# A change to a kernel

A Trainium2 kernel in raw Bass. Each change is traced through the code before it is run; then its result is given, and at the end why.

## The inputs

From the reference program:

~~~python
kernel_name = 'mk_gnn_resnorm_d2_gnn_r8_7746ac'
_drawn_inputs = setup_inputs
def setup_inputs(seed: int=0):
    np.random.seed(seed)
    _w = jnp.asarray
    def _rec_inputs():
        import jax
        import jax.numpy as jnp
        _gk = jax.random.key(seed)
        x = -0.0002117 + 1 * jax.random.normal(jax.random.fold_in(_gk, 1), (12500, 256), jnp.float32)
        src = jax.random.randint(jax.random.fold_in(_gk, 2), (200000,), 0, 12500, jnp.int32)
        dst = jax.random.randint(jax.random.fold_in(_gk, 3), (200000,), 0, 12500, jnp.int32)
        _o = jnp.argsort(dst, stable=True)
        src = src[_o]
        dst = dst[_o]
        return (x, src, dst)
    x, src, dst = _rec_inputs()
    def _L0_gnn_setup():
        import jax, jax.numpy as jnp
        import numpy as np
        N, D_DIM, K, R = (12500, 256, 4, 16)
        E_RAND = 200000
        ETA, LAM, C = (0.5, 0.1, 0.5)
        key = jax.random.key(seed)
        k1, k2, k3, k4 = jax.random.split(key, 4)
        Z = jax.random.normal(k1, (N, D_DIM), jnp.float32)
        U = jax.random.normal(k2, (K, D_DIM, R), jnp.float32) / np.float32(np.sqrt(D_DIM))
        Dmat = jax.random.normal(k3, (D_DIM, D_DIM), jnp.float32) / np.float32(np.sqrt(D_DIM))
        head_w = jnp.ones((K,), jnp.float32) / K
        rnd = jax.random.randint(k4, (2, E_RAND), 0, N)
        loops = jnp.stack([jnp.arange(N), jnp.arange(N)])
        edge_index = jnp.concatenate([rnd, loops], axis=1)
        return {'Z': Z, 'U': U, 'Dmat': Dmat, 'head_w': head_w, 'edge_index': edge_index}
    _L0_gnn_all = _L0_gnn_setup()
    _L0_gnn_in = {k: v for k, v in _L0_gnn_all.items() if k in ('U', 'Dmat', 'head_w')}
    del _L0_gnn_all
    def _L1_gnn_setup():
        import jax, jax.numpy as jnp
        import numpy as np
        N, IN_CH, HEADS, OUT_CH, E = (6250, 256, 4, 64, 100000)
        key = jax.random.key(seed)
        k1, k2, k3, k4, k5 = jax.random.split(key, 5)
        x = jax.random.normal(k1, (N, IN_CH), dtype=jnp.float32)
        edge_index = jax.random.randint(k2, (2, E), 0, N, dtype=jnp.int64)
        bw = float(np.sqrt(6.0 / (IN_CH + HEADS * OUT_CH)))
        ba = float(np.sqrt(6.0 / (HEADS + OUT_CH)))
        weight = jax.random.uniform(k3, (IN_CH, HEADS * OUT_CH), jnp.float32, -bw, bw)
        attn_l = jax.random.uniform(k4, (HEADS, OUT_CH), jnp.float32, -ba, ba)
        attn_r = jax.random.uniform(k5, (HEADS, OUT_CH), jnp.float32, -ba, ba)
        return {'x': x, 'edge_index': edge_index, 'weight': weight, 'attn_l': attn_l, 'attn_r': attn_r}
    _L1_gnn_all = _L1_gnn_setup()
    _L1_gnn_in = {k: v for k, v in _L1_gnn_all.items() if k in ('weight', 'attn_l', 'attn_r')}
    del _L1_gnn_all
    return {'x': x, 'src': src, 'dst': dst, 'L0_gnn_U': _L0_gnn_in['U'], 'L0_gnn_Dmat': _L0_gnn_in['Dmat'], 'L0_gnn_head_w': _L0_gnn_in['head_w'], 'L1_gnn_weight': _L1_gnn_in['weight'], 'L1_gnn_attn_l': _L1_gnn_in['attn_l'], 'L1_gnn_attn_r': _L1_gnn_in['attn_r']}
def setup_inputs(seed=0):
    import zlib
    import numpy as np
    out = dict(_drawn_inputs(seed))
    spreads = {'L0_gnn_head_w': (0.25, 0.6)}
    factors = {'L0_gnn_U': 2.913}
    for name, (base, spread) in spreads.items():
        noise = np.random.default_rng([zlib.crc32(name.encode()), seed]).standard_normal(out[name].shape)
        drawn = base * np.exp(spread * noise) if base else spread * noise
        out[name] = jnp.asarray(drawn.astype(out[name].dtype))
    for name, factor in factors.items():
        out[name] = (out[name] * factor).astype(out[name].dtype)
    return out
~~~

## The kernel

This version passes the check below. Parts that the changes do not touch are left out, as marked.

~~~python
from contextlib import ExitStack
import numpy as np
import concourse.bass as bass
from concourse import mybir
from concourse.alu_op_type import AluOpType as ALU
F32 = mybir.dt.float32
I32 = mybir.dt.int32
BF16 = mybir.dt.bfloat16
ACT = mybir.ActivationFunctionType
AX_X = mybir.AxisListType.X
P = 128
N = 12500
E = 200000
D = 256
DC = D // P
K, R = 4, 16
KR = K * R
H, O = 4, 64
HO = H * O
NT = -(-N // P)
ET = -(-E // P)
LASTN = N - (NT - 1) * P
B = 32
S = -(-(ET + NT) // P) * P
SG = S // P
NB = S // B
G = 8
NG = B // G
Q = 4
NSPARE = 4
ZP = 3
AW = KR + K
XW = HO + H
WW = XW + H
NEG = -1e30
PAD = P * (NT + 2)
ETA, LAM, EPS = 0.5, 0.1, 1e-5
T7 = 7
NG7 = NT // T7
HALVES = ((0, 4), (4, T7))
YT = 2
NY = NT // YT
ADDED_BY_PE = (0, 2, 4, 6)
YB = 4
XB = 6
L1_GROUPS = tuple((n, min(n + 7, NT - 7)) for n in range(0, NT - 7, 7)) + ((NT - 7, NT - 3), (NT - 3, NT))
NL1 = len(L1_GROUPS)
SCAN_PARTS = tuple((c, min(c + 6, AW)) for c in range(0, AW, 6))
assert NT % YT == 0 and NY == NB - 3 and G == 2 * Q
assert NG7 // 2 == 7 and NT % (2 * T7) == 0 and S % (2 * B) == 0 and ET + NT <= S and E % P in (0, 64)
def spread(ap, axis, n):
    shape = list(ap.shape)
    shape[axis] = n
    return ap.broadcast_to(shape)
class Count:
    def __init__(self):
        self.base, self.n, self.i, self.per = 0, 0, None, 0
    def loop(self, i, per):
        self.base, self.n, self.i, self.per = self.base + self.n, 0, i, per
    def end(self, trips):
        assert self.n == self.per, (self.n, self.per)
        self.base, self.n, self.i, self.per = self.base + self.per * trips, 0, None, 0
    def next(self):
        self.n += 1
        return self.base + self.n + (self.i * self.per if self.i is not None else 0)
def program(nc, x, src, dst, u, dmat, head_w, weight, attn_l, attn_r, out):
    ctx = ExitStack()
    with ctx:
        def sb(name, shape, dt=F32):
            return ctx.enter_context(nc.sbuf_tensor(name, shape, dt))
        def sem(name):
            return ctx.enter_context(nc.semaphore(name))
        dst_rows = nc.dram_tensor("dst_rows", (S, P), I32).ap()
        src_rows = nc.dram_tensor("src_rows", (S, P), I32).ap()
        reset_rows = nc.dram_tensor("reset_rows", (S, P), F32).ap()
        z_table = nc.dram_tensor("z_table", (NT * P, KR), F32).ap()
        xmz_table = nc.dram_tensor("xmz_table", (NT * P, D), F32).ap()
        x1_table = nc.dram_tensor("x1_table", (NT * P, D), F32).ap()
        arena = sb("arena", [P, NT * D])
        at = [0]
        def part(width):
            a = arena[:, at[0]:at[0] + width]
            at[0] += width
            assert at[0] <= NT * D
            return a
# ... lines 86 to 94 left out
        sums = part(AW * (B + 1)).rearrange("p (c j) -> p c j", c=AW)
# ... lines 96 to 106 left out
        acc = sb("acc", [P, NT + 1 + NSPARE, AW])
# ... lines 108 to 119 left out
        arow = tspace[32:33, :]
# ... lines 121 to 157 left out
        keepf = xin_flat[:, 0:AW * (B + 1)].rearrange("p (c j) -> p c j", c=AW)
        xat = [AW * (B + 1)]
        def xpart(width):
            a = xin_flat[:, xat[0]:xat[0] + width]
            xat[0] += width
            assert xat[0] <= 2 * T7 * D
            return a
        prod = xpart(G * KR).rearrange("p (j c) -> p j c", j=G)
        fwd0, fwd, rev0, rev, xexp, eexp = [xpart(P) for _ in range(6)]
        xTb_flat = xTb[:, :, :, :].rearrange("p h t d -> p (h t d)")
        state = xTb_flat[:, 0:AW * (B + 1)].rearrange("p (c j) -> p c j", c=AW)
        yat = AW * (B + 1)
        resets = xTb_flat[:, yat:yat + 2 * (P + 1)].rearrange("p (h e) -> p h e", h=2)
        yat += 2 * (P + 1)
        logits = xTb_flat[:, yat:yat + 2 * P].rearrange("p (h q) -> p h q", h=2)
        dspace = sb("dspace", [P, 2, YT, D])
        dm, gs = dspace[:, 0], dspace[:, 1]
        gT = dspace[:, :, :, :].rearrange("p h t d -> p h (t d)")
        ur = sb("ur", [P, DC, K, R])
        wur = sb("wur", [P, DC, K, R])
        wx = sb("wx", [P, DC, WW])
        attn = sb("attn", [1, 2 * HO])
# ... lines 180 to 197 left out
        psum = [ctx.enter_context(nc.psum_tensor(f"bank{i}", [P, 512], F32)) for i in range(8)]
# ... lines 199 to 210 left out
        v_step = sem("v_step")
# ... lines 212 to 225 left out
        heads_ready, heads_row = sem("heads_ready"), sem("heads_row")
        back_ready, back_col = sem("back_ready"), sem("back_col")
        x_ready, e_ready, ratio_ready, et_ready = sem("x_ready"), sem("e_ready"), sem("ratio_ready"), sem("et_ready")
        z_parts, scale_ready = sem("z_parts"), sem("scale_ready")
        weighted, hi_ready, rest_ready, mid_ready, parts_ready = (
            sem("weighted"), sem("hi_ready"), sem("rest_ready"), sem("mid_ready"), sem("parts_ready"))
        sums_ps, sums_copied, keep_ready, scan_done, state_stored = (
            sem("sums_ps"), sem("sums_copied"), sem("keep_ready"), sem("scan_done"), sem("state_stored"))
        keeprow_ready = sem("keeprow_ready")
        resets_in = [sem(f"resets_in{h}") for h in range(2)]
        xe_in, x_last_in, xe_ps, xe_copied = sem("xe_in"), sem("x_last_in"), sem("xe_ps"), sem("xe_copied")
        xmz_ps, xmz_copied, xmz_out = sem("xmz_ps"), sem("xmz_copied"), sem("xmz_out")
        xmz_in = [sem(f"xmz_in{i}") for i in range(XB)]
        x2_in = [sem(f"x2_in{i}") for i in range(NG7)]
        rec_ready, agn_ready, aT_ps, aT_ready, y_ps, y_summed, y_added = (
            sem("rec_ready"), sem("agn_ready"), sem("aT_ps"), sem("aT_ready"), sem("y_ps"), sem("y_summed"), sem("y_added"))
        var_ready, rstd_ready, nb_ready, x1_ready = sem("var_ready"), sem("rstd_ready"), sem("nb_ready"), sem("x1_ready")
        table_out = sem("table_out")
        rows_in = [[sem(f"rows_in{h}{t}") for t in range(T7)] for h in range(2)]
# ... lines 245 to 247 left out
            sem("var2_ready"), sem("rstd2_ready"), sem("nb2_ready"), sem("out_ready"))
        out_sent = [sem(f"out_sent{i}") for i in range(2)]
        FULL = E // P
        HALF = E - FULL * P
        G12 = (SG - 1) * P
        def rows_of(table, t, n):
            return table[bass.ds(t * P, n * P), :].rearrange("(t p) c -> p t c", p=P)
        def summed_by_dve(n):
            return sum(t % T7 not in ADDED_BY_PE for t in range(n + 1))
        block = ctx.enter_context(nc.Block())
        @block.sync
        def _(sp):
            sp.wait_ge(pads_set, 1)
            for e, tile in ((dst, dst_sb), (src, src_sb)):
                sp.dma_start(tile[:, 0:SG - 1, :], e[0:G12 * P].rearrange("(g p e) -> p g e", p=P, e=P)).then_inc(edges_in, 16)
                sp.dma_start(tile[0:FULL - G12, SG - 1, :], e[G12 * P:FULL * P].rearrange("(p e) -> p e", e=P)).then_inc(edges_in, 16)
                sp.dma_start(tile[FULL - G12:FULL - G12 + 1, SG - 1, 0:HALF], e[FULL * P:E].rearrange("(p e) -> p e", p=1)).then_inc(edges_in, 16)
            for c in range(DC):
                sp.dma_start(ur[:, c, :, :], u[:, c * P:(c + 1) * P, :].rearrange("k p r -> p k r")).then_inc(u_in, 16)
            def load_x(buf, g, signal):
                if type(g) is int and g == NG7 - 1:
                    sp.dma_start(xin[:, buf, 0:T7 - 1, :], rows_of(x, g * T7, T7 - 1)).then_inc(signal[buf], 16)
                    sp.dma_start(xin[0:LASTN, buf, T7 - 1, :], x[N - LASTN:N, :]).then_inc(signal[buf], 16)
                else:
                    sp.dma_start(xin[:, buf, :, :], rows_of(x, g * T7, T7)).then_inc(signal[buf], 16)
# ... lines 273 to 282 left out
            def next_x(g, h):
                sp.wait_ge(xt_ps, T7 * (g + 1))
                load_x(h, g + 2, x_in)
            def z_to_table(g):
                sp.wait_ge(zf_copied, 2 * (g + 1))
                sp.dma_start(rows_of(z_table, g * T7, T7), zf[:, bass.ds(g * T7, T7), :]).then_inc(z_out, 16)
            next_x(0, 0)
            next_x(1, 1)
# ... lines 291 to 303 left out
            def load_resets(b, h):
                sp.dma_start(resets[:, h, 0:P], spread(reset_rows[bass.ds(b * B, B), :].rearrange("j (a e) -> j a e", a=1), 1, K)
                             ).then_inc(resets_in[h], 16)
# ... lines 307 to 309 left out
            def load_tiles(n):
                if type(n) is int and n == NY - 1:
                    sp.dma_start(dspace[0:LASTN, 0, YT - 1, :], x[N - LASTN:N, :]).then_inc(x_last_in, 16)
                    sp.wait_ge(x_last_in, 16)
                    sp.dma_start(dspace[:, 0, 0:YT - 1, :], rows_of(x, n * YT, YT - 1)).then_inc(xe_in, 16)
                else:
                    sp.dma_start(dspace[:, 0, :, :], rows_of(x, n * YT, YT)).then_inc(xe_in, 16)
            def turn(b, h, store, load):
                sp.wait_ge(x_ready, b - 1)
                load_resets(b, h)
                if store:
                    sp.wait_ge(xmz_copied, b - 1)
                    sp.dma_start(rows_of(xmz_table, (b - 2) * YT, YT), xmz.rearrange("p (t d) -> p t d", t=YT)).then_inc(xmz_out, 16)
                if load:
                    load_tiles(b - 1)
# ... lines 325 to 331 left out
            def load_rows(g):
                if g == NG7 - 1:
                    sp.dma_start(x1[:, g * T7:NT - 1, :], rows_of(x, g * T7, T7 - 1)).then_inc(x2_in[g], 16)
                    sp.dma_start(x1[0:LASTN, NT - 1, :], x[N - LASTN:N, :]).then_inc(x2_in[g], 16)
                else:
                    sp.dma_start(x1[:, g * T7:(g + 1) * T7, :], rows_of(x, g * T7, T7)).then_inc(x2_in[g], 16)
            def load_xmz(g):
                sp.dma_start(xmz_buf[g % XB], rows_of(xmz_table, g * T7, T7)).then_inc(xmz_in[g % XB], 16)
            sp.wait_ge(zd_ready, NG * NB)
            sp.wait_ge(logits_ready, NB)
            for g in range(5):
                load_rows(g)
            sp.wait_ge(xmz_out, 16 * NY)
            sp.wait_ge(sums_ps, (B // Q) * NB)
            for g in range(2):
                load_xmz(g)
            sp.wait_ge(parts_ready, NG * NB)
            for g in range(5, 8):
                load_rows(g)
            sp.wait_ge(scan_done, NB)
            for g in range(2, 4):
                load_xmz(g)
            for g in range(8, NG7):
                load_rows(g)
            sp.wait_ge(state_stored, S)
            for g in range(4, XB):
                load_xmz(g)
            for g in range(NG7):
                if g + XB < NG7:
                    sp.wait_ge(y_added, (g + 1) * T7)
                    load_xmz(g + XB)
                sp.wait_ge(x1_ready, (g + 1) * T7)
                sp.dma_start(rows_of(x1_table, g * T7, T7), x1[:, g * T7:(g + 1) * T7, :]).then_inc(table_out, 16)
            for g, (n0, n1) in enumerate(L1_GROUPS):
# ... lines 366 to 374 left out
        def _(pool):
            nc.gpsimd.iota(iota_i[:, :], [[1, P]], base=0, channel_multiplier=0).then_inc(iotas, 1)
            nc.gpsimd.iota(stepno_i[:, :], [[P, SG]], base=0, channel_multiplier=1).then_inc(iotas, 1)
            pool.wait_ge(iotas, 2)
            nc.gpsimd.iota(arow, [[0, S // NSPARE], [1, NSPARE]], base=NT + 1, channel_multiplier=0).then_inc(iotas, 1)
            pool.wait_ge(walk_ready, 1)
            pool.wait_ge(rows_out, 32)
            for table, tile in ((dst_rows, dst_step), (src_rows, src_step)):
                for g in range(SG):
                    pool.indirect_dma_start(tile[:, g, :], None, table,
                                            bass.IndirectOffsetOnAxis(ap=istep_i[:, g:g + 1], axis=0)).then_inc(tiles_gathered, 16)
            pool.wait_ge(z_out, 16 * NG7)
            def gather_block(h, free):
                for g in range(NG):
                    if free is not None:
                        pool.wait_ge(parts_ready, free + g + 1)
                        nc.gpsimd.nop(nofuse=True)
                    for j in range(g * G, (g + 1) * G):
                        pool.indirect_dma_start(zs[:, h, j, 0:KR], None, z_table,
                                                bass.IndirectOffsetOnAxis(ap=sidx[:, h, j:j + 1], axis=0)).then_inc(gathered[h][g], 16)
            for b in range(2):
                pool.wait_ge(idx_ready, b + 1)
                gather_block(b, None)
            with nc.gpsimd.Fori(1, NB // 2) as i:
                for h in range(2):
                    pool.wait_ge(idx_ready, 2 * i + h + 1)
                    nc.gpsimd.nop(nofuse=True)
                    gather_block(h, (2 * i + h - 2) * NG)
            b = NB - 2
            pool.wait_ge(scan_done, b + 1)
            pool.wait_ge(state_stored, B * b)
            for g in range(NG):
                _, tiles = nc.values_load_multi_w_load_instructions(
                    arow[0:1, b * B + g * G:b * B + (g + 1) * G], engines=[mybir.EngineType.Pool], min_val=0, max_val=NT + NSPARE,
                    skip_runtime_bounds_check_because="the vector engine has clamped the node tile")
                for u in range(g * G, (g + 1) * G):
                    if u >= NSPARE:
                        pool.wait_ge(state_stored, B * b + u - NSPARE + 1)
                    nc.gpsimd.tensor_copy(acc[:, bass.ds(tiles[u % G], 1), :].rearrange("p a c -> p (a c)"), state[:, :, 1 + u]
                                          ).then_inc(state_stored, 1)
            for g in range(NG7):
                pool.wait_ge(rec_ready, 1 if g < 2 else 2)
                a = acc[:, g * T7:(g + 1) * T7, 0:KR].rearrange("p t (k r) -> p t k r", r=R)
                nc.gpsimd.tensor_tensor(a, a, spread(rec[:, g * T7:(g + 1) * T7, :].rearrange("p t (k a) -> p t k a", a=1), 3, R),
                                        ALU.mult).then_inc(agn_ready, 1)
            pool.wait_ge(table_out, 16 * NG7)
            for n in range(NT):
                h, t = n // T7 % 2, n % T7
                if n >= 2 * T7:
                    pool.wait_ge(gT_ps, n - 2 * T7 + 1)
                pool.indirect_dma_start(xin[:, h, t, :], None, x1_table,
                                        bass.IndirectOffsetOnAxis(ap=src1[:, n:n + 1], axis=0)).then_inc(rows_in[h][t], 16)
                pool.indirect_dma_start(xTb[:, h, t, :], None, x1_table,
                                        bass.IndirectOffsetOnAxis(ap=dst1[:, n:n + 1], axis=0)).then_inc(rows_in[h][t], 16)
        @block.vector
        def _(dve):
            vn = Count()
            PERIOD_STEPS = 3 + 9 + 3
            V = nc.vector
# ... lines 434 to 587 left out
            for s in range(2):
                for half in range(2):
                    ts = slice(half * NT // 2, (half + 1) * NT // 2)
                    dve.wait_ge(z_parts, 2 * s + half + 1)
                    to = zf[:, ts, :] if s == 0 else z3[:, ts, ZP - 1, :]
                    V.tensor_tensor(to, zf[:, ts, :], z3[:, ts, s, :], ALU.subtract).then_inc(z_rest, 1)
            def copy_indices(b, h):
                V.tensor_copy(didx[:, h, :], dslot[:, bass.ds(b * B, B)]).then_inc(v_step, 1)
                dve.wait_ge(v_step, vn.next())
            def make_onehot(b, h, g, reused):
                if reused and g == 0:
                    dve.wait_ge(sums_ps, (b - 1) * (B // Q))
                for j in range(g * G, (g + 1) * G):
                    last = V.tensor_scalar(onehot[:, h, j, :], iota_b[:, :], didx[:, h, j:j + 1], None, ALU.is_equal)
                last.then_inc(onehot_ready, 1)
            def head_products(b, h, g, uses):
                dve.wait_ge(zd_ready, NG * b + g + 1)
                dve.wait_ge(gathered[h][g], 16 * G * uses)
                V.tensor_tensor(prod[:, :, :], zs[:, h, g * G:(g + 1) * G, 0:KR],
                                zd_ps[g % 2][:, :].rearrange("p (j c) -> p j c", j=G), ALU.mult).then_inc(zd_used, 1)
                dve.wait_ge(zd_used, NG * b + g + 1)
                last = V.tensor_reduce(logits[:, h, g * G * K:(g + 1) * G * K], prod[:, :, :].rearrange("p j (k r) -> p (j k) r", r=R),
                                       AX_X, ALU.add)
                if g == NG - 1:
                    last.then_inc(logits_ready, 1)
                else:
                    last.then_inc(v_step, 1)
                    dve.wait_ge(v_step, vn.next())
            def copy_next_indices(b, h):
                V.tensor_copy(sidx[:, h, :], sslot[:, bass.ds(b * B, B)]).then_inc(idx_ready, 1)
            def by_head(row, k):
                return row.rearrange("a (j k) -> a j k", k=K)[:, :, k]
            def scan_steps(b, first, last=False):
                dve.wait_ge(keep_ready, b + 1)
                for c0, c1, r in ((0, KR, R), (KR, AW, 1)):
                    k1 = keepf[:, c0:c1, 1].rearrange("p (k r) -> p k r", r=r)
                    f = fac[:, :].rearrange("p (k a) -> p k a", a=1)
                    scaled = V.scalar_tensor_tensor(k1, spread(f, 2, r) if r > 1 else f, 1.0, k1, ALU.add, ALU.mult)
                scaled.then_inc(v_step, 1)
                dve.wait_ge(v_step, vn.next())
                dve.wait_ge(sums_copied, (b + 1) * (B // Q))
                if not first:
                    dve.wait_ge(state_stored, B * b)
                for c0, c1 in SCAN_PARTS:
                    part_done = V.tensor_tensor_scan(state[:, c0:c1, :].rearrange("p c j -> p (c j)"), keepf[:, c0:c1, :].rearrange("p c j -> p (c j)"),
                                                     sums[:, c0:c1, :].rearrange("p c j -> p (c j)"), 0.0, ALU.mult, ALU.add)
                part_done.then_inc(scan_done, 1)
                if not last:
                    dve.wait_ge(scan_done, b + 1)
                    V.tensor_copy(sums[:, :, 0], state[:, :, B]).then_inc(v_step, 1)
                    dve.wait_ge(v_step, vn.next())
            def period(b, h, uses, reused=True, more_idx=True, more=True):
                first = type(b) is int and b == 0
                rs = resets[:, h, :]
                rs_rev = rs[:, P:0:-1]
                def next_onehot(g):
                    if more:
                        make_onehot(b + 1, 1 - h, g, reused)
                for g in range(NG):
                    if not more and g == NG - 1:
                        scan_steps(b - 1, False)
                    head_products(b, h, g, uses)
                if more_idx:
                    copy_next_indices(b + 2, h)
                dve.wait_ge(resets_in[h], 16 * uses)
                V.tensor_reduce(inmin[:, :], rs[:, 1:P], AX_X, ALU.min)
                dve.wait_ge(lt_ready, b + 1)
                V.tensor_tensor_scan(fwd0, rs[:, 0:P], mid_ps[:, 0:P], NEG, ALU.add, ALU.max).then_inc(ends_ready, 1)
                if more:
                    copy_indices(b + 1, 1 - h)
# ... lines 658 to 662 left out
                V.tensor_tensor(rmin[0:1, :], rows[0:1, 1, :], rows[0:1, 2, :], ALU.min)
                V.tensor_tensor(rnext[0:1, 0:P - K], rows[0:1, 1, 0:P - K], rows[0:1, 2, K:P], ALU.add).then_inc(v_step, 1)
                dve.wait_ge(v_step, vn.next())
                for k in range(K):
# ... lines 667 to 672 left out
                dve.wait_ge(v_step, vn.next())
                V.tensor_tensor_scan(fwd, rs[:, 0:P], mid_ps[:, 0:P], ccol[:, :], ALU.add, ALU.max).then_inc(v_step, 1)
                dve.wait_ge(v_step, vn.next())
                V.tensor_tensor_scan(rev0[:, ::-1], rs_rev, fwd[:, ::-1], NEG, ALU.add, ALU.max).then_inc(heads_ready, 1)
                next_onehot(2)
                dve.wait_ge(heads_row, b + 1)
# ... lines 679 to 690 left out
                dve.wait_ge(v_step, vn.next())
                V.tensor_tensor_scan(rev[:, ::-1], rs_rev, fwd[:, ::-1], dcol[:, :], ALU.add, ALU.max).then_inc(v_step, 1)
                dve.wait_ge(v_step, vn.next())
                V.tensor_tensor(xexp, mid_ps[:, 0:P], rev, ALU.subtract).then_inc(x_ready, 1)
                if not first and more:
                    scan_steps(b - 1, type(b) is int and b == 1)
                dve.wait_ge(et_ready, b + 1)
                V.tensor_copy(zs[:, h, :, KR:AW], mid_ps[:, 0:P].rearrange("p (j k) -> p j k", k=K)).then_inc(weights_read, 1)
                dve.wait_ge(weights_read, b + 1)
                for g in range(NG):
                    z = zs[:, h, g * G:(g + 1) * G, 0:KR].rearrange("p j (k r) -> p j k r", r=R)
                    w = spread(zs[:, h, g * G:(g + 1) * G, KR:AW].rearrange("p j (k a) -> p j k a", a=1), 3, R)
                    V.tensor_tensor(z, z, w, ALU.mult).then_inc(weighted, 1)
                dve.wait_ge(scale_ready, b + 1)
                V.tensor_scalar(fac[:, :], row_ps[:, 386:386 + K], 1.0, first_col[:, h:h + 1], ALU.subtract, ALU.mult).then_inc(v_step, 1)
                dve.wait_ge(v_step, vn.next())
                for s, rounded, left in ((0, hi_ready, rest_ready), (1, mid_ready, parts_ready)):
                    for g in range(NG):
                        js = slice(g * G, (g + 1) * G)
                        dve.wait_ge(rounded, NG * b + g + 1)
                        V.tensor_tensor(zs[:, h, js, :] if s == 0 else wparts[:, js, ZP - 1, :], zs[:, h, js, :], wparts[:, js, s, :],
                                        ALU.subtract).then_inc(left, 1)
# ... lines 713 to 715 left out
            period(0, 0, 1, reused=False)
            period(1, 1, 1)
            with nc.vector.Fori(1, NB // 2 - 1) as i:
                vn.loop(i - 1, 2 * PERIOD_STEPS)
                for h in range(2):
                    period(2 * i + h, h, i + 1)
                vn.end(NB // 2 - 2)
            period(NB - 2, 0, NB // 2, more_idx=False)
            period(NB - 1, 1, NB // 2, more_idx=False, more=False)
            scan_steps(NB - 1, False, last=True)
            dve.wait_ge(state_stored, S)
            dve.wait_ge(xmz_out, 16 * NY)
            for t0, t1 in ((0, 2 * T7), (2 * T7, NT)):
                V.tensor_scalar(rec[:, t0:t1, :], acc[:, t0:t1, KR:AW], 1e-16, None, ALU.add).then_inc(v_step, 1)
                dve.wait_ge(v_step, vn.next())
                V.reciprocal(rec[:, t0:t1, :], rec[:, t0:t1, :]).then_inc(rec_ready, 1)
            def inverse_variance(h, m, ready):
                V.tensor_scalar(rstd[:, h, 0:m, 2], mv[:, h, 0:m, 1], EPS, None, ALU.add).then_inc(v_step, 1)
                dve.wait_ge(v_step, vn.next())
                V.reciprocal(rstd[:, h, 0:m, 2], rstd[:, h, 0:m, 2]).then_inc(ready, 1)
            def norm_bias(h, m, g, rooted, ready):
                dve.wait_ge(rooted, g + 1)
                V.scalar_tensor_tensor(rstd[:, h, 0:m, 1], mv[:, h, 0:m, 0], -1.0, rstd[:, h, 0:m, 0], ALU.mult, ALU.mult).then_inc(ready, 1)
            def row(n):
                return x1[:, n, :]
            def add_rows(n):
                g, t = n // T7, n % T7
                summed = psum[2 + n % YB][:, 0:D] if t in ADDED_BY_PE else xmz_buf[g % XB][:, t, :]
                return V.scalar_tensor_tensor(row(n), summed, 0.0, row(n), ALU.max, ALU.add)
            added = 0
            for k in range(NT + 6):
                if k < NT:
# ... lines 748 to 752 left out
                    if t not in ADDED_BY_PE:
                        b = xmz_buf[g % XB][:, t, :]
                        V.tensor_tensor(b, psum[2 + k % YB][:, 0:D], b, ALU.add).then_inc(y_summed, 1)
                if 1 <= k <= NT:
                    n = k - 1
# ... lines 758 to 830 left out
        def _(pe):
            T = nc.tensor
            def steps_of(b, g):
                _, tiles = nc.values_load_multi_w_load_instructions(
                    trow[0:1, bass.ds(b * B + g * G, G)], engines=[mybir.EngineType.PE], min_val=0, max_val=NT,
                    skip_runtime_bounds_check_because="the vector engine has clamped the node tile")
                return tiles
# ... lines 838 to 842 left out
            def transpose_x(h, t, r):
                for c in range(DC):
                    last = T.transpose(psum[r][:, c * P:(c + 1) * P], xin[:, h, t, c * P:(c + 1) * P], ident[:, :])
                last.then_inc(xt_ps, 1)
            def project_half(g, h, q):
                t0, t1 = HALVES[q]
                if not (type(g) is int and g == 0):
                    pe.wait_ge(zf_copied, 2 * g + q - 1)
                pe.wait_ge(xt_copied, T7 * g + t1)
                for c in range(DC):
                    last = T.matmul(psum[2 + q][0:KR, 0:(t1 - t0) * P], ur[:, c, :, :].rearrange("p k r -> p (k r)"),
                                    xTb[:, h, t0:t1, c * P:(c + 1) * P], start=(c == 0), stop=(c == DC - 1))
                last.then_inc(zT_ps, 1)
            def turn_half(g, q):
                t0, t1 = HALVES[q]
                pe.wait_ge(zT_copied, 2 * g + q + 1)
                T.nop(nofuse=True)
                for t in range(t0, t1):
                    last = T.transpose(psum[2 + q][:, (t - t0) * KR:(t - t0 + 1) * KR], zT[:, t * P:(t + 1) * P], ident[0:KR, 0:KR])
                last.then_inc(zf_ps, 1)
# ... lines 863 to 900 left out
            def transpose_table(n, table):
                pe.wait_ge(tab_read, n + 1)
                for g in range(SG):
                    last = T.transpose(psum[4 + g // 4][:, (g % 4) * P:(g % 4 + 1) * P], table[:, g, :], ident[:, :])
                last.then_inc(tab_ps, 1)
            def fold_and_slots():
                pe.wait_ge(prep_read, 5)
                for c in range(DC):
                    last = T.matmul(psum[4][0:KR, 0:D], wur[:, c, :, :].rearrange("p k r -> p (k r)"), mz[:, c, :], start=(c == 0), stop=(c == DC - 1))
                last.then_inc(prep_ps, 1)
                pe.wait_ge(prep_read, 6)
                pe.wait_ge(dloc_ready, 2)
                T.matmul(psum[7][:, 0:SG], shift[:, :], lastcol[:, 1:SG + 1], start=True, stop=False)
                T.matmul(psum[7][:, 0:SG], corner[:, :], lastcol[:, 0:SG], start=False, stop=True).then_inc(plast_ready, 1)
                transpose_table(0, dloc)
            project(4, False, False)
            def tiles_by_step():
                pe.wait_ge(tab_read, 3)
                for g in range(SG):
                    last = T.matmul(psum[4 + g // 4][0:1, (g % 4) * P:(g % 4 + 1) * P], tstep[:, g:g + 1], ident[:, :], start=True, stop=True)
                last.then_inc(tab_ps, 1)
# ... lines 922 to 934 left out
            def transpose_onehots(b, h, g):
                if g >= 2 or not (type(b) is int and b == 0):
                    pe.wait_ge(oneT_ready, NG * b + g - 1)
                pe.wait_ge(onehot_ready, NG * b + g + 1)
                for u in range(G):
                    last = T.transpose(tr_ps[g % 2][:, u * P:(u + 1) * P], onehot[:, h, g * G + u, :], ident_b[:, :])
                last.then_inc(oneT_ps, 1)
            def expand(b, g):
                tiles = steps_of(b, g)
                if g >= 2 or not (type(b) is int and b == 0):
                    pe.wait_ge(zd_used, NG * b + g - 1)
                pe.wait_ge(oneT_ready, NG * b + g + 1)
                for u in range(G):
                    for s in range(ZP):
                        last = T.matmul(zd_ps[g % 2][:, u * KR:(u + 1) * KR], onehotT[:, g * G + u, :],
                                        z3[:, bass.ds(tiles[u], 1), s, :].rearrange("p a c -> p (a c)"), start=(s == 0), stop=(s == ZP - 1))
                last.then_inc(zd_ready, 1)
# ... lines 952 to 962 left out
            def period(b, h, more=True, dense=True):
                def next_transposes(g):
                    if more:
                        transpose_onehots(b + 1, 1 - h, g)
                def multiply_x(t):
                    for c in range(DC):
                        last = T.matmul(zd_ps[1][:, t * D:(t + 1) * D], dspace[:, 1, t, c * P:(c + 1) * P], mz[:, c, :],
                                        start=(c == 0), stop=(c == DC - 1))
                    if t == YT - 1:
                        last.then_inc(xmz_ps, 1)
                pe.wait_ge(logits_ready, b + 1)
                T.transpose(mid_ps[:, 0:P], logits[:, h, :], ident[:, :]).then_inc(lt_ready, 1)
                pe.wait_ge(ends_ready, b + 1)
                T.matmul(row_ps[0:1, 0:P], fwd0[:, P - 1:P], ident[:, :], start=True, stop=True)
                T.matmul(row_ps[0:1, P:2 * P], inmin[:, :], ident[:, :], start=True, stop=True)
                T.matmul(row_ps[0:1, 2 * P:3 * P], resets[:, h, 0:1], ident[:, :], start=True, stop=True).then_inc(ends_row, 1)
                next_transposes(0)
                if dense:
                    pe.wait_ge(xe_in, 16 * b)
                    T.nop(nofuse=True)
                    for t in range(YT):
                        for c in range(DC):
                            last = T.transpose(zd_ps[0][:, t * D + c * P:t * D + (c + 1) * P], dspace[:, 0, t, c * P:(c + 1) * P], ident[:, :])
                    last.then_inc(xe_ps, 1)
                pe.wait_ge(carry_ready, b + 1)
                T.matmul(row_ps[:, 384:385], carry[0:1, 0:P], ones[0:1, 0:1], start=True, stop=True).then_inc(carry_col, 1)
                next_transposes(1)
                pe.wait_ge(heads_ready, b + 1)
                T.matmul(row_ps[0:1, 0:P], rev0[:, 0:1], ident[:, :], start=True, stop=True).then_inc(heads_row, 1)
                next_transposes(2)
                pe.wait_ge(back_ready, b + 1)
                T.matmul(row_ps[:, 385:386], backx[0:1, :], ones[0:1, 0:1], start=True, stop=True).then_inc(back_col, 1)
                next_transposes(3)
                if dense:
                    pe.wait_ge(xe_copied, b)
                    multiply_x(0)
                pe.wait_ge(e_ready, b + 1)
                T.transpose(mid_ps[:, 0:P], eexp, ident[:, :]).then_inc(et_ready, 1)
                pe.wait_ge(ratio_ready, b + 1)
                T.matmul(row_ps[:, 386:386 + K], ones[0:1, :], ratio[0:1, 1, :], start=True, stop=True).then_inc(scale_ready, 1)
                if dense:
                    multiply_x(1)
                if more:
                    expand(b + 1, 0)
                    if dense:
                        pe.wait_ge(xmz_copied, b)
                    expand(b + 1, 1)
                add_up(b, h, 0, 2)
                if more:
                    expand(b + 1, 2)
                add_up(b, h, 2, 4)
                if more:
                    expand(b + 1, 3)
                add_up(b, h, 4, 8)
# ... lines 1017 to 1028 left out
            def transpose_sums(g):
                pe.wait_ge(agn_ready, g + 1)
                if g >= 1:
                    pe.wait_ge(aT_ready, 2 * g)
                T.nop(nofuse=True)
                for t in range(T7):
                    last = T.transpose(psum[t // 4][0:KR, (t % 4) * P:(t % 4 + 1) * P], acc[:, g * T7 + t, 0:KR], ident[:, :])
                    if t in (3, T7 - 1):
                        last.then_inc(aT_ps, 1)
# ... lines 1038 to 1057 left out
            def transpose_rows(n):
                h, t = n // T7 % 2, n % T7
                pe.wait_ge(rows_in[h][t], 32 * (n // (2 * T7) + 1))
                if n >= 2:
                    pe.wait_ge(gT_ready, n - 1)
                for a, rows_of_tile in enumerate((xin, xTb)):
                    for c in range(DC):
                        last = T.transpose(psum[n % 2][:, (a * DC + c) * P:(a * DC + c + 1) * P], rows_of_tile[:, h, t, c * P:(c + 1) * P], ident[:, :])
                last.then_inc(gT_ps, 1)
            def project_rows(n):
                if n >= YB:
                    pe.wait_ge(xt1_copied, n - YB + 1)
                pe.wait_ge(gT_ready, n + 1)
                to = psum[2 + n % YB]
                for c in range(DC):
                    T.matmul(to[:, 0:XW], gT[:, n % 2, (DC + c) * P:(DC + c + 1) * P], wx[:, c, 0:XW], start=(c == 0), stop=False)
                for c in range(DC):
                    last = T.matmul(to[:, HO:XW], gT[:, n % 2, c * P:(c + 1) * P], wx[:, c, XW:WW], start=False, stop=(c == DC - 1))
                last.then_inc(xt1_ps, 1)
# ... lines 1077 to 1082 left out
        def _(act):
            A = nc.scalar
            def copy_zT(g, q):
                t0, t1 = HALVES[q]
                act.wait_ge(zT_ps, 2 * g + q + 1)
                if not (type(g) is int and g == 0):
                    act.wait_ge(zf_ps, 2 * g + q - 1)
                A.activation(zT[:, t0 * P:t1 * P], psum[2 + q][0:KR, 0:(t1 - t0) * P], ACT.Copy).then_inc(zT_copied, 1)
            def copy_z(g, q):
                t0, t1 = HALVES[q]
                act.wait_ge(zf_ps, 2 * g + q + 1)
                A.activation(zf[:, bass.ds(g * T7 + t0, t1 - t0), :].rearrange("p t c -> p (t c)"), psum[2 + q][:, 0:(t1 - t0) * KR],
                             ACT.Copy).then_inc(zf_copied, 1)
# ... lines 1096 to 1128 left out
            def store_states(b, g):
                _, tiles = nc.values_load_multi_w_load_instructions(
                    arow[0:1, bass.ds(b * B + g * G, G)], engines=[mybir.EngineType.Activation], min_val=0, max_val=NT + NSPARE,
                    skip_runtime_bounds_check_because="the vector engine has clamped the node tile")
                if g == 0:
                    act.wait_ge(scan_done, b + 1)
                    if not (type(b) is int and b == 0):
                        act.wait_ge(state_stored, B * b)
                for u in range(g * G, (g + 1) * G):
                    if u >= NSPARE:
                        act.wait_ge(state_stored, B * b + u - NSPARE + 1)
                    A.activation(acc[:, bass.ds(tiles[u % G], 1), :].rearrange("p a c -> p (a c)"), state[:, :, 1 + u], ACT.Copy
                                 ).then_inc(state_stored, 1)
            def copy_onehots(b, h, g):
                if not (type(b) is int and b == 0):
                    act.wait_ge(zd_ready, NG * (b - 1) + g + 1)
                act.wait_ge(oneT_ps, NG * b + g + 1)
                if g == 0:
                    A.activation(first_col[:, h:h + 1], tr_ps[0][:, 0:1], ACT.Copy)
                A.activation(onehotT[:, g * G:(g + 1) * G, :].rearrange("p j e -> p (j e)"), tr_ps[g % 2][:, :], ACT.Copy).then_inc(oneT_ready, 1)
            def copy_keeps(b):
                A.activation(keepf[:, :, 1:B + 1], spread(keep[:, bass.ds(b * B, B)].rearrange("p (a j) -> p a j", a=1), 1, AW),
                             ACT.Copy).then_inc(keep_ready, 1)
# ... lines 1152 to 1163 left out
            def period(b, h, more=True, dense=True):
                first = type(b) is int and b == 0
                states = not (type(b) is int and b < 2)
                if more:
                    copy_onehots(b + 1, 1 - h, 0)
                if dense:
                    act.wait_ge(xe_ps, b)
                    A.activation(dspace[:, 1, :, :].rearrange("p t d -> p (t d)"), zd_ps[0][:, :], ACT.Copy).then_inc(xe_copied, 1)
                if states:
                    store_states(b - 2, 2)
                if more:
                    copy_onehots(b + 1, 1 - h, 1)
                if states:
                    store_states(b - 2, 3)
                if more:
                    copy_onehots(b + 1, 1 - h, 2)
                act.wait_ge(x_ready, b + 1)
                A.activation(eexp, xexp, ACT.Exp, scale=float(R) ** -0.5).then_inc(e_ready, 1)
                A.activation(ratio[0:1, 1, :], ratio[0:1, 0, :], ACT.Exp, scale=float(R) ** -0.5).then_inc(ratio_ready, 1)
                if more:
                    copy_onehots(b + 1, 1 - h, 3)
                if dense:
                    act.wait_ge(xmz_ps, b)
                    if not (type(b) is int and b == 1):
                        act.wait_ge(xmz_out, 16 * (b - 1))
                    A.activation(xmz, zd_ps[1][:, :], ACT.Copy, bias=-ETA * LAM).then_inc(xmz_copied, 1)
                if not first:
                    act.wait_ge(sums_ps, (B // Q) * b)
                for s, made, rounded in ((0, weighted, hi_ready), (1, rest_ready, mid_ready)):
                    for g in range(NG):
                        js = slice(g * G, (g + 1) * G)
                        act.wait_ge(made, NG * b + g + 1)
                        A.activation(wparts[:, js, s, :], zs[:, h, js, :], ACT.Copy).then_inc(rounded, 1)
                copy_sums(b, first, not more)
                if not first and more:
                    store_states(b - 1, 0)
                    store_states(b - 1, 1)
            act.wait_ge(tab_read, 8)
            for g in range(NG):
                copy_onehots(0, 0, g)
            period(0, 0, dense=False)
            period(1, 1)
            with nc.scalar.Fori(1, NB // 2 - 1) as i:
                for h in range(2):
                    period(2 * i + h, h)
            period(NB - 2, 0, dense=False)
            period(NB - 1, 1, more=False, dense=False)
            for g in range(NG):
                store_states(NB - 1, g)
            def root(g, h, m, variance, ready):
                act.wait_ge(variance, g + 1)
                A.activation(rstd[:, h, 0:m, 0], rstd[:, h, 0:m, 2], ACT.Sqrt).then_inc(ready, 1)
            def copy_sums_T(g):
                if g >= 2:
                    act.wait_ge(y_ps, (g - 1) * T7)
                for q in range(2):
                    act.wait_ge(aT_ps, 2 * g + q + 1)
                    n = 4 if q == 0 else T7 - 4
                    A.activation(aT[g % 2][:, q * 4 * P:(q * 4 + n) * P], psum[q][0:KR, 0:n * P], ACT.Copy).then_inc(aT_ready, 1)
            def norm_row(n, h, t):
                return A.activation(x1[:, n, :], x1[:, n, :], ACT.Identity, bias=rstd[:, h, t, 1:2], scale=rstd[:, h, t, 0:1])
# ... lines 1225 to 1233 left out
            def copy_rows_T(n):
                act.wait_ge(gT_ps, n + 1)
                if n >= 2:
                    act.wait_ge(xt1_ps, n - 1)
                A.activation(gT[:, n % 2, :], psum[n % 2][:, :], ACT.Copy).then_inc(gT_ready, 1)
            def copy_xt(n, g, n0):
                act.wait_ge(xt1_ps, n + 1)
                if n == n0 and g >= 2:
                    act.wait_ge(xt_used, g - 1)
                A.activation(xto[:, g % 2, n - n0, 0:XW], psum[2 + n % YB][:, 0:XW], ACT.Copy).then_inc(xt1_copied, 1)
            def exp_logits(g, n0, n1):
                act.wait_ge(lg_ready, g + 1)
                z = lg[:, g % 2, 0:n1 - n0, :]
                A.activation(z, z, ACT.Exp).then_inc(lg_exp, 1)
            def finish_group(g, n0, n1):
                root(g, g % 2, n1 - n0, var2_ready, rstd2_ready)
                act.wait_ge(nb2_ready, g + 1)
                for n in range(n0, n1):
                    last = norm_row(n, g % 2, n - n0)
                last.then_inc(out_ready, 1)
# ... lines 1254 to 1265 left out
_INS = ["x", "src", "dst", "L0_gnn_U", "L0_gnn_Dmat", "L0_gnn_head_w", "L1_gnn_weight", "L1_gnn_attn_l", "L1_gnn_attn_r"]
def kernel(**inputs):
# ... lines 1268 to 1271 left out
    for name in _INS:
        a = np.ascontiguousarray(inputs[name])
        arrays[f"in_{name}"] = a
        args.append(nc.dram_tensor(f"in_{name}", a.shape, mybir.dt.from_np(a.dtype), kind="ExternalInput").ap())
    out = nc.dram_tensor("out_0", (N, D), F32, kind="ExternalOutput").ap()
# ... lines 1277 to 1280 left out
~~~

## The check

Each version is built for the chip and then run in the instruction-level simulator with its race detector on. The run must end, and the outputs must be finite and agree with the reference within bounds. A version can fail by a data race, a semaphore race, a deadlock, NaN or inf, wrong values, a read of memory that it has not written, or a refusal by the build. The simulator fills memory that was never written with NaN and refuses most reads of bytes that still belong to an earlier tile.

## Change 1, to the kernel above

~~~diff
--- before.py
+++ after.py
@@ -167,6 +167,7 @@
         xTb_flat = xTb[:, :, :, :].rearrange("p h t d -> p (h t d)")
         state = xTb_flat[:, 0:AW * (B + 1)].rearrange("p (c j) -> p c j", c=AW)
         yat = AW * (B + 1)
+        state_a = arena[:, 4 * T7 * D:4 * T7 * D + AW * (B + 1)].rearrange("p (c j) -> p c j", c=AW)
         resets = xTb_flat[:, yat:yat + 2 * (P + 1)].rearrange("p (h e) -> p h e", h=2)
         yat += 2 * (P + 1)
         logits = xTb_flat[:, yat:yat + 2 * P].rearrange("p (h q) -> p h q", h=2)
@@ -232,6 +233,7 @@
         sums_ps, sums_copied, keep_ready, scan_done, state_stored = (
             sem("sums_ps"), sem("sums_copied"), sem("keep_ready"), sem("scan_done"), sem("state_stored"))
         keeprow_ready = sem("keeprow_ready")
+        last_stored = [sem(f"last_stored{i}") for i in range(2)]
         resets_in = [sem(f"resets_in{h}") for h in range(2)]
         xe_in, x_last_in, xe_ps, xe_copied = sem("xe_in"), sem("x_last_in"), sem("xe_ps"), sem("xe_copied")
         xmz_ps, xmz_copied, xmz_out = sem("xmz_ps"), sem("xmz_copied"), sem("xmz_out")
@@ -254,6 +256,8 @@
             return table[bass.ds(t * P, n * P), :].rearrange("(t p) c -> p t c", p=P)
         def summed_by_dve(n):
             return sum(t % T7 not in ADDED_BY_PE for t in range(n + 1))
+        def by_pool(u):
+            return u % NSPARE == NSPARE - 1
         block = ctx.enter_context(nc.Block())
         @block.sync
         def _(sp):
@@ -339,21 +343,23 @@
                 sp.dma_start(xmz_buf[g % XB], rows_of(xmz_table, g * T7, T7)).then_inc(xmz_in[g % XB], 16)
             sp.wait_ge(zd_ready, NG * NB)
             sp.wait_ge(logits_ready, NB)
-            for g in range(5):
+            for g in range(4):
                 load_rows(g)
             sp.wait_ge(xmz_out, 16 * NY)
             sp.wait_ge(sums_ps, (B // Q) * NB)
             for g in range(2):
                 load_xmz(g)
             sp.wait_ge(parts_ready, NG * NB)
-            for g in range(5, 8):
+            for g in range(6, 8):
                 load_rows(g)
             sp.wait_ge(scan_done, NB)
             for g in range(2, 4):
                 load_xmz(g)
-            for g in range(8, NG7):
+            sp.wait_ge(state_stored, B * (NB - 1))
+            for g in (4, 5, *range(8, NG7)):
                 load_rows(g)
-            sp.wait_ge(state_stored, S)
+            sp.wait_ge(last_stored[0], B - B // NSPARE)
+            sp.wait_ge(last_stored[1], B // NSPARE)
             for g in range(4, XB):
                 load_xmz(g)
             for g in range(NG7):
@@ -410,8 +416,22 @@
                 for u in range(g * G, (g + 1) * G):
                     if u >= NSPARE:
                         pool.wait_ge(state_stored, B * b + u - NSPARE + 1)
-                    nc.gpsimd.tensor_copy(acc[:, bass.ds(tiles[u % G], 1), :].rearrange("p a c -> p (a c)"), state[:, :, 1 + u]
+                    nc.gpsimd.tensor_copy(acc[:, bass.ds(tiles[u % G], 1), :].rearrange("p a c -> p (a c)"), state_a[:, :, 1 + u]
                                           ).then_inc(state_stored, 1)
+            b = NB - 1
+            for g in range(NG):
+                _, tiles = nc.values_load_multi_w_load_instructions(
+                    arow[0:1, b * B + g * G:b * B + (g + 1) * G], engines=[mybir.EngineType.Pool], min_val=0, max_val=NT + NSPARE,
+                    skip_runtime_bounds_check_because="the vector engine has clamped the node tile")
+                if g == 0:
+                    pool.wait_ge(scan_done, b + 1)
+                    pool.wait_ge(state_stored, B * b)
+                for u in range(g * G, (g + 1) * G):
+                    if by_pool(u):
+                        if u >= NSPARE:
+                            pool.wait_ge(last_stored[1], u // NSPARE)
+                        nc.gpsimd.tensor_copy(acc[:, bass.ds(tiles[u % G], 1), :].rearrange("p a c -> p (a c)"), state[:, :, 1 + u]
+                                              ).then_inc(last_stored[1], 1)
             for g in range(NG7):
                 pool.wait_ge(rec_ready, 1 if g < 2 else 2)
                 a = acc[:, g * T7:(g + 1) * T7, 0:KR].rearrange("p t (k r) -> p t k r", r=R)
@@ -617,7 +637,7 @@
                 V.tensor_copy(sidx[:, h, :], sslot[:, bass.ds(b * B, B)]).then_inc(idx_ready, 1)
             def by_head(row, k):
                 return row.rearrange("a (j k) -> a j k", k=K)[:, :, k]
-            def scan_steps(b, first, last=False):
+            def begin_scan(b):
                 dve.wait_ge(keep_ready, b + 1)
                 for c0, c1, r in ((0, KR, R), (KR, AW, 1)):
                     k1 = keepf[:, c0:c1, 1].rearrange("p (k r) -> p k r", r=r)
@@ -626,16 +646,21 @@
                 scaled.then_inc(v_step, 1)
                 dve.wait_ge(v_step, vn.next())
                 dve.wait_ge(sums_copied, (b + 1) * (B // Q))
+            def scan_parts(to, parts):
+                for c0, c1 in parts:
+                    part_done = V.tensor_tensor_scan(to[:, c0:c1, :].rearrange("p c j -> p (c j)"), keepf[:, c0:c1, :].rearrange("p c j -> p (c j)"),
+                                                     sums[:, c0:c1, :].rearrange("p c j -> p (c j)"), 0.0, ALU.mult, ALU.add)
+                return part_done
+            def end_scan(b, frm):
+                dve.wait_ge(scan_done, b + 1)
+                V.tensor_copy(sums[:, :, 0], frm[:, :, B]).then_inc(v_step, 1)
+                dve.wait_ge(v_step, vn.next())
+            def scan_steps(b, first):
+                begin_scan(b)
                 if not first:
                     dve.wait_ge(state_stored, B * b)
-                for c0, c1 in SCAN_PARTS:
-                    part_done = V.tensor_tensor_scan(state[:, c0:c1, :].rearrange("p c j -> p (c j)"), keepf[:, c0:c1, :].rearrange("p c j -> p (c j)"),
-                                                     sums[:, c0:c1, :].rearrange("p c j -> p (c j)"), 0.0, ALU.mult, ALU.add)
-                part_done.then_inc(scan_done, 1)
-                if not last:
-                    dve.wait_ge(scan_done, b + 1)
-                    V.tensor_copy(sums[:, :, 0], state[:, :, B]).then_inc(v_step, 1)
-                    dve.wait_ge(v_step, vn.next())
+                scan_parts(state, SCAN_PARTS).then_inc(scan_done, 1)
+                end_scan(b, state)
             def period(b, h, uses, reused=True, more_idx=True, more=True):
                 first = type(b) is int and b == 0
                 rs = resets[:, h, :]
@@ -643,9 +668,15 @@
                 def next_onehot(g):
                     if more:
                         make_onehot(b + 1, 1 - h, g, reused)
+                        return
+                    if g == 0:
+                        begin_scan(b - 1)
+                    n = len(SCAN_PARTS) // NG
+                    part_done = scan_parts(state_a, SCAN_PARTS[g * n:(g + 1) * n])
+                    if g == NG - 1:
+                        part_done.then_inc(scan_done, 1)
+                        end_scan(b - 1, state_a)
                 for g in range(NG):
-                    if not more and g == NG - 1:
-                        scan_steps(b - 1, False)
                     head_products(b, h, g, uses)
                 if more_idx:
                     copy_next_indices(b + 2, h)
@@ -722,8 +753,11 @@
                 vn.end(NB // 2 - 2)
             period(NB - 2, 0, NB // 2, more_idx=False)
             period(NB - 1, 1, NB // 2, more_idx=False, more=False)
-            scan_steps(NB - 1, False, last=True)
-            dve.wait_ge(state_stored, S)
+            begin_scan(NB - 1)
+            dve.wait_ge(state_stored, B * (NB - 2))
+            scan_parts(state, SCAN_PARTS).then_inc(scan_done, 1)
+            dve.wait_ge(last_stored[0], B - B // NSPARE)
+            dve.wait_ge(last_stored[1], B // NSPARE)
             dve.wait_ge(xmz_out, 16 * NY)
             for t0, t1 in ((0, 2 * T7), (2 * T7, NT)):
                 V.tensor_scalar(rec[:, t0:t1, :], acc[:, t0:t1, KR:AW], 1e-16, None, ALU.add).then_inc(v_step, 1)
@@ -1208,8 +1242,21 @@
                     period(2 * i + h, h)
             period(NB - 2, 0, dense=False)
             period(NB - 1, 1, more=False, dense=False)
+            b, n = NB - 1, 0
             for g in range(NG):
-                store_states(NB - 1, g)
+                _, tiles = nc.values_load_multi_w_load_instructions(
+                    arow[0:1, b * B + g * G:b * B + (g + 1) * G], engines=[mybir.EngineType.Activation], min_val=0, max_val=NT + NSPARE,
+                    skip_runtime_bounds_check_because="the vector engine has clamped the node tile")
+                if g == 0:
+                    act.wait_ge(scan_done, b + 1)
+                    act.wait_ge(state_stored, B * b)
+                for u in range(g * G, (g + 1) * G):
+                    if not by_pool(u):
+                        if n >= NSPARE - 1:
+                            act.wait_ge(last_stored[0], n - NSPARE + 2)
+                        A.activation(acc[:, bass.ds(tiles[u % G], 1), :].rearrange("p a c -> p (a c)"), state[:, :, 1 + u], ACT.Copy
+                                     ).then_inc(last_stored[0], 1)
+                        n += 1
             def root(g, h, m, variance, ready):
                 act.wait_ge(variance, g + 1)
                 A.activation(rstd[:, h, 0:m, 0], rstd[:, h, 0:m, 2], ACT.Sqrt).then_inc(ready, 1)
~~~

### Trace

1. Hunks in order.
   - `state_a`: arena columns 7168 to 9412, viewed as 68 by 33.
   - Two semaphores `last_stored[0..1]` and `by_pool(u)`, true for u%4==3.
   - Sync: row groups 4 and 5 move behind `state_stored >= B*(NB-1)`; groups 8 to 13 move behind it too; `xmz` 4 and 5 wait on `last_stored`.
   - Pool: block 50 copies from `state_a`; block 51 gains copies for u%4==3.
   - Vector: `scan_steps` is split; block 50's scan is spread over `next_onehot(0..3)` of period 51 into `state_a`; block 51's scan waits for 1600.
   - Activation: block 51 stores only u%4!=3, counted on `last_stored[0]`.

2. Constants. NT=98, S=1664, SG=13, NB=52, B=32, NG=4, AW=68, B+1=33, T7=7, NG7=14. `SCAN_PARTS` is range(0,68,6), 12 parts, so n=3 and the four calls cover parts 0-2, 3-5, 6-8, 9-11. No part is skipped.

3. Do live bytes lie under `state_a`? One row group is 7*256=1792 columns, so group 4 is 7168 to 8960 and group 5 is 8960 to 10752. The passing version already loads group 4 after `zd_ready >= 208` and `logits_ready >= 52`, so bytes up to 8960 are dead then. For 8960 to 9412, the part list is left out. `z3` is indexed to tile NT with ZP=3 and KR=64; if it holds bf16 (its partner `onehotT` is made from the bf16 one-hot), 99 tiles take 99*3*64*2/4 = 9504 columns, which would cover 9412 if it stands first. That placement is consistent with the load gates but is not printed.

4. Are the old reads finished when the Vector engine writes there? The writes come in `next_onehot(0)` at the earliest, after all four `head_products(51, ...)`. The last waits `zd_ready >= NG*51+4 = 208`, which is `expand`'s final matmul, the last printed reader of `z3`. The placement of the calls for g=0,1,3 is not printed; g=2 is after the `rev0` scan. All follow the head loop, since the body prints that loop first. The `z3` reads are therefore ordered before the writes.

5. Does a row load land on live `state_a`? Groups 0 to 3 end at 7168, and groups 6 and 7 start at 10752, clear on both sides. Groups 4 and 5 wait for 32*51=1632 on `state_stored`. Pool's block 50 copies take it from 1600 to 1632, and they are the only engine readers besides `end_scan`. The read in `end_scan` of column 32 is followed on Vector by the scan for `scan_done` 52, which sync awaits first. Every reader is covered.

6. Could the early `next_onehot` scan block for ever? `begin_scan(50)` waits `keep_ready >= 51` and `sums_copied >= 408`. Those come from Activation's period 50, after PE's `add_up(50, ..)`, before whose last call stands `expand(51,3)`, needing `zd_used >= 206`, met by `head_products(51,1)`. All four head products precede the call. The body of `copy_sums` is left out; the scan formerly stood one head product earlier, so its demands for block 50 are met no later. No cycle forms.

7. Does `v_step` stay in step? In the loop, `scan_steps` still issues one increment in `begin_scan` and one in `end_scan`, matching the final 3 in `PERIOD_STEPS`. In period 51 the calls sit in unrolled code. A trouble case is a call between an outer increment and its wait, where `vn.next()` would pass early. The visible call for g=2 follows `.then_inc(heads_ready, 1)`, outside such a pair. For g=0 and g=3 the lines are left out.

8. Is `fac` still block 50's? It is rewritten only after `scale_ready >= 52` in period 51, and `begin_scan(50)` reads it earlier. `keepf` is scaled once, then awaited through `v_step`; the later parts read it on the same queue, strict FIFO by the Trainium skill's account of the Vector engine. `scan_done` goes up only on part 11, the last of that FIFO.

9. Block 51 into `state`. The old wait for 1632 became `B*(NB-2)=1600`. Since block 50 lives in `state_a`, only blocks 0 to 49 read `state`, which is exactly 1600. Can Pool's block 50 increments fake that count? Pool waits `state_stored >= 1600` itself before its first copy, so they cannot. `sums[:, :, 0]` is refreshed from `state_a` column 32 in `end_scan`, awaited before the block 51 scan.

10. Block 51 stores. Spare slots are NT+1+s%4, since B is divisible by 4. Pool always takes spare NT+4 and Activation the other three. Pool at u=7 waits `last_stored[1] >= 1`, at u=31 waits 7: all earlier Pool copies done. Activation at n=3 (u=4) waits 1, the earlier user of spare NT+1 being n=0; at n=23 (u=30) it waits 21, covering n=20 (u=26). Totals are 24 and 8, equal to `B - B // NSPARE` and `B // NSPARE`. Both engines first wait `state_stored >= 1632`, so spares from block 50 are settled.

11. Can Pool and Activation hit the same non-spare slot? Within block 51 a node tile should be written at its final step only. Trailing padding steps might aim at slot NT several times; the lines forming `arow` are left out. The four-step rotation of spares would have no purpose if consecutive steps shared a slot, which argues against it, though a collision here would be a data race.

12. Consumers. Vector waits both `last_stored` counts before reading `acc` for `rec`; Pool's multiplies wait on `rec_ready`; `xmz` 4 and 5, loaded once `state` is free, wait on both counts. Does any printed line still ask for `state_stored` of 1664? Sync and Vector were the two, and both changed. Each count is raised only by the compute copies of one engine, so no semaphore race arises on the new names.

13. Legality. Pool's new copy is SBUF to SBUF fp32, with no PSUM operand. The scans' SBUF inputs and outputs start at partition 0. Two semaphores are added; the Trainium skill gives 256 per core, and the visible lists stay below that. `begin_scan`'s operands are unchanged.

14. Weighing. No printed line yields a fault. The riskiest new access is the Vector scan into arena 7168 to 9412 while `z3` may still be read; `dve.wait_ge(zd_ready, NG * b + g + 1)` closes it at 208. Residual doubt rests on columns 8960 to 9412, the unseen `next_onehot` positions, and padding tiles in `arow`. A pass is forecast.

Verdict before the run: it passes the check (chance of passing: 80 in 100).

### Result

The version passed the check. It also gave the right result on a Trainium2 chip.

## Why change 1 passed

A near version failed with a data race:

~~~text
RaceCondition: Single-core race (core 0)
WRITE(arena) without proper synchronization with prior op READ(arena) which is Pool instruction #1730, but this WRITE is only synchronized with Pool instructions through #8. The current op is SDMA packets on HWDGE queue of SP (qSPDynamicHW) engines 0,1,2,3,4,5,6,7,8,9,10,11,12,13,14,15 (#202 on engine 0).
Prior Instruction I-1207 :  PL TensorCopy out=[dt.float32@acc_set:R[Pool_tmp_1212][[7004, 128], [1, 68]]] in=[dt.float32@arena_set+7200:[[25088, 128], [33, 68]]]  update:S[state_stored]++1
[cut]
~~~

From that version to this one:

~~~diff
--- before.py
+++ after.py
@@ -351,5 +351,5 @@
                 load_xmz(g)
             sp.wait_ge(parts_ready, NG * NB)
-            for g in range(5, 8):
+            for g in range(6, 8):
                 load_rows(g)
             sp.wait_ge(scan_done, NB)
@@ -357,5 +357,5 @@
                 load_xmz(g)
             sp.wait_ge(state_stored, B * (NB - 1))
-            for g in (4, *range(8, NG7)):
+            for g in (4, 5, *range(8, NG7)):
                 load_rows(g)
             sp.wait_ge(last_stored[0], B - B // NSPARE)
~~~

The easiest break is a row load landing on `state_a` while Pool still reads it. `state_a` takes arena columns 7168 to 9412; with `x1` laid over the whole arena (its definition is left out, but NT*D columns is the arena's width), row group 4 fills 7168 to 8960 and group 5 fills 8960 to 10752, so 452 columns lie under group 5.

In the near version `range(5, 8)` loaded group 5 after `parts_ready`, which does not cover Pool's copies out of `state_a`. Its message names a Pool TensorCopy reading arena offset 7200, 68 elements at step 33. That is 7168 + 32, the `state_a[:, :, 1 + u]` of u = 31, reaching 7200 + 67*33 = 9411. The racing write is an SP DMA ordered with Pool only through #8. The message does not print its group; it is likely group 5, the only load that the two hunks move.

Here `for g in (4, 5, *range(8, NG7))` stands behind `sp.wait_ge(state_stored, B * (NB - 1))`, that is 1632. Activation's first 50 blocks give 1600, and Pool waits for 1600 before adding 32, so 1632 means that every Pool copy out of `state_a` has completed. `scan_done >= NB`, awaited earlier on sync, covers Vector's own read in `end_scan`. The rule, that an overwrite by a DMA must be synchronized with each earlier read by another engine, comes from the message; the counts come from the code.

The trace in hindsight. The forecast was right. Step 5 decided it: it put groups 4 and 5 behind 1632 and named Pool's copies as the readers. One step is false.

Step 7: "one increment in `begin_scan` and one in `end_scan`, matching the final 3": those are two; the third is the `fac` step of `period`.

Step 14 ranks the `z3` overlap as the riskiest access; the near run, repaired by moving the group 5 load alone, points to that load of step 5 as the exposed one. Step 3's `z3` dtype and place are guesses, and steps 4, 6, 7 and 11 rested partly on left-out lines (`next_onehot` positions, `copy_sums`, how `arow` is finished). The pass settles that no fault the check detects arises there, and the separate chip run gave right results.

To carry over. When a scratch buffer is laid over space that later loads refill, compute its column range against each load, including one that it overlaps only in part, and check that each such load waits, directly or through another engine, for counts that show each engine's last read complete.
